# Expert weights packed into one transfer per expert, with a four-slot ring in SBUF

A Trainium2 kernel in raw Bass, reviewed for correctness before it was run.

## The reference

~~~python
import numpy as np
import jax
import jax.numpy as jnp
def _softmax(x, axis=-1):
    return jax.nn.softmax(x, axis=axis)
def _gelu(x):
    return jax.nn.gelu(x, approximate=True)
def _silu(x):
    return jax.nn.silu(x)
def _sigmoid(x):
    return jax.nn.sigmoid(x)
def _layernorm(x, axis=-1, eps=1e-05):
    m = jnp.mean(x, axis=axis, keepdims=True)
    v = jnp.var(x, axis=axis, keepdims=True)
    return (x - m) / jnp.sqrt(v + eps)
def _scatter_add(tgt, idx, src, axis=0):
    return tgt.at[idx].add(src)
def _segment_sum(src, seg, n):
    return jax.ops.segment_sum(src, seg, n)
kernel_name = 'mk_decoder_preln_d1_seqx_r8_d7824b'
def setup_inputs(seed: int=0):
    np.random.seed(seed)
    _w = jnp.asarray
    def _rec_inputs():
        import jax
        import jax.numpy as jnp
        _rk = jax.random.key(seed)
        x = -0.0002928 + 1 * jax.random.normal(jax.random.fold_in(_rk, 1), (16, 128, 128), jnp.float32)
        _lenS = 128 - jax.random.randint(jax.random.fold_in(_rk, 7), (16,), 0, max(1, 128 // 4) + 1, jnp.int32)
        _lenS2 = 128 - jax.random.randint(jax.random.fold_in(_rk, 8), (16,), 0, max(1, 128 // 4) + 1, jnp.int32)
        _ctx_1024P = jax.random.normal(jax.random.fold_in(_rk, 11), (16, 16, 128), jnp.float32)
        _ctx_1024c = jax.random.dirichlet(jax.random.fold_in(_rk, 511), 0.3 * jnp.ones((16,), jnp.float32), (16, 128))
        _ctx_1024t = jnp.einsum('bsk,bkd->bsd', _ctx_1024c, _ctx_1024P)
        _ctx_1024t = _ctx_1024t * jax.lax.rsqrt(jnp.mean(jnp.square(_ctx_1024t)) + 1e-12) * 0.953939
        ctx_1024 = -1.39393e-06 + 0.999914 * (_ctx_1024t + 0.3 * jax.random.normal(jax.random.fold_in(_rk, 611), (16, 128, 128), jnp.float32))
        return (x, ctx_1024)
    x, ctx_1024 = _rec_inputs()
    def _L0_attn_setup():
        import jax, jax.numpy as jnp
        import numpy as np
        B, S, IN_DIM, D_MODEL, NUM_HEADS = (4, 256, 128, 128, 16)
        HEAD_DIM = D_MODEL // NUM_HEADS
        CAUSAL = True
        NEG = -9000000000000000.0
        def _xavier(key, shape):
            fan_out, fan_in = shape
            limit = (6.0 / (fan_in + fan_out)) ** 0.5
            return jax.random.uniform(key, shape, jnp.float32, -limit, limit)
        key = jax.random.key(seed)
        ks = jax.random.split(key, 5)
        x = jax.random.normal(ks[0], (B, S, IN_DIM), jnp.float32)
        Wq = _xavier(ks[1], (D_MODEL, IN_DIM))
        Wk = _xavier(ks[2], (D_MODEL, IN_DIM))
        Wv = _xavier(ks[3], (D_MODEL, IN_DIM))
        Wo = _xavier(ks[4], (D_MODEL, D_MODEL))
        bq = jnp.zeros((D_MODEL,), jnp.float32)
        bk = jnp.zeros((D_MODEL,), jnp.float32)
        bv = jnp.zeros((D_MODEL,), jnp.float32)
        bo = jnp.zeros((D_MODEL,), jnp.float32)
        return {'x': x, 'Wq': Wq, 'bq': bq, 'Wk': Wk, 'bk': bk, 'Wv': Wv, 'bv': bv, 'Wo': Wo, 'bo': bo}
    _L0_attn_all = _L0_attn_setup()
    _L0_attn_in = {k: v for k, v in _L0_attn_all.items() if k in ('Wq', 'bq', 'Wk', 'bk', 'Wv', 'bv', 'Wo', 'bo')}
    del _L0_attn_all
    def _L0_xattn_setup():
        import jax, jax.numpy as jnp
        import numpy as np
        EMBED_PHI = 128
        EMBED_F = 128
        HIDDEN_F = 128
        N_HEADS = 16
        B, S = (2, 256)
        key = jax.random.key(seed)
        ks = jax.random.split(key, 9)
        sphi = 1.0 / np.sqrt(EMBED_PHI)
        sf = 1.0 / np.sqrt(EMBED_F)
        sh = 1.0 / np.sqrt(HIDDEN_F)
        return {'q': jax.random.normal(ks[0], (B, S, EMBED_PHI), jnp.float32), 'k': jax.random.normal(ks[1], (B, S, EMBED_PHI), jnp.float32), 'v': jax.random.normal(ks[2], (B, S, EMBED_F), jnp.float32), 'Wq': jax.random.normal(ks[3], (HIDDEN_F, EMBED_PHI), jnp.float32) * sphi, 'Wk': jax.random.normal(ks[4], (HIDDEN_F, EMBED_PHI), jnp.float32) * sphi, 'Wv': jax.random.normal(ks[5], (HIDDEN_F, EMBED_F), jnp.float32) * sf, 'bv': jax.random.normal(ks[6], (HIDDEN_F,), jnp.float32) * sf, 'Wo': jax.random.normal(ks[7], (EMBED_F, HIDDEN_F), jnp.float32) * sh, 'bo': jax.random.normal(ks[8], (EMBED_F,), jnp.float32) * sh}
    _L0_xattn_all = _L0_xattn_setup()
    _L0_xattn_in = {k: v for k, v in _L0_xattn_all.items() if k in ('Wq', 'Wk', 'Wv', 'bv', 'Wo', 'bo')}
    del _L0_xattn_all
    def _L0_ffn_setup():
        import jax, jax.numpy as jnp
        import numpy as np
        import math
        B, S, D = (4, 256, 128)
        E, DFF = (16, 256)
        CAP_FACTOR = 2.0
        ROUTER_HIDDEN = 128
        CAPACITY = int(math.ceil(S * CAP_FACTOR / E))
        key = jax.random.key(seed)
        ks = jax.random.split(key, 6)
        def uinit(k, shape, fan_in):
            bound = math.sqrt(3.0) * math.sqrt(1.0 / 3.0) / math.sqrt(fan_in)
            return jax.random.uniform(k, shape, jnp.float32, -bound, bound)
        return {'hidden_states': jax.random.normal(ks[0], (B, S, D), jnp.float32), 'router_w1': jax.random.normal(ks[1], (D, ROUTER_HIDDEN), jnp.float32) / math.sqrt(D), 'router_w2': jax.random.normal(ks[2], (ROUTER_HIDDEN, E), jnp.float32) / math.sqrt(ROUTER_HIDDEN), 'w1': uinit(ks[3], (E, D, DFF), D), 'w2': uinit(ks[4], (E, D, DFF), D), 'w3': uinit(ks[5], (E, DFF, D), DFF)}
    _L0_ffn_all = _L0_ffn_setup()
    _L0_ffn_in = {k: v for k, v in _L0_ffn_all.items() if k in ('router_w1', 'router_w2', 'w1', 'w2', 'w3')}
    del _L0_ffn_all
    return {'x': x, 'ctx_1024': ctx_1024, 'L0_attn_Wq': _L0_attn_in['Wq'], 'L0_attn_bq': _L0_attn_in['bq'], 'L0_attn_Wk': _L0_attn_in['Wk'], 'L0_attn_bk': _L0_attn_in['bk'], 'L0_attn_Wv': _L0_attn_in['Wv'], 'L0_attn_bv': _L0_attn_in['bv'], 'L0_attn_Wo': _L0_attn_in['Wo'], 'L0_attn_bo': _L0_attn_in['bo'], 'L0_xattn_Wq': _L0_xattn_in['Wq'], 'L0_xattn_Wk': _L0_xattn_in['Wk'], 'L0_xattn_Wv': _L0_xattn_in['Wv'], 'L0_xattn_bv': _L0_xattn_in['bv'], 'L0_xattn_Wo': _L0_xattn_in['Wo'], 'L0_xattn_bo': _L0_xattn_in['bo'], 'L0_ffn_router_w1': _L0_ffn_in['router_w1'], 'L0_ffn_router_w2': _L0_ffn_in['router_w2'], 'L0_ffn_w1': _L0_ffn_in['w1'], 'L0_ffn_w2': _L0_ffn_in['w2'], 'L0_ffn_w3': _L0_ffn_in['w3']}
def reference(x, ctx_1024, L0_attn_Wq, L0_attn_bq, L0_attn_Wk, L0_attn_bk, L0_attn_Wv, L0_attn_bv, L0_attn_Wo, L0_attn_bo, L0_xattn_Wq, L0_xattn_Wk, L0_xattn_Wv, L0_xattn_bv, L0_xattn_Wo, L0_xattn_bo, L0_ffn_router_w1, L0_ffn_router_w2, L0_ffn_w1, L0_ffn_w2, L0_ffn_w3):
    import jax
    import jax.numpy as jnp
    def _L0_attn_ref(x, Wq, bq, Wk, bk, Wv, bv, Wo, bo):
        import jax, jax.numpy as jnp
        import numpy as np
        B, S, IN_DIM, D_MODEL, NUM_HEADS = (4, 256, 128, 128, 16)
        HEAD_DIM = D_MODEL // NUM_HEADS
        CAUSAL = True
        NEG = -9000000000000000.0
        def _xavier(key, shape):
            fan_out, fan_in = shape
            limit = (6.0 / (fan_in + fan_out)) ** 0.5
            return jax.random.uniform(key, shape, jnp.float32, -limit, limit)
        batch, seq, _ = x.shape
        q = x @ Wq.T + bq
        k = x @ Wk.T + bk
        v = x @ Wv.T + bv
        def split(t):
            return t.reshape(batch, seq, NUM_HEADS, HEAD_DIM).transpose(0, 2, 1, 3)
        q, k, v = (split(q), split(k), split(v))
        scores = jnp.einsum('bhqd,bhkd->bhqk', q, k) / jnp.sqrt(jnp.float32(HEAD_DIM))
        if CAUSAL:
            mask = jnp.tril(jnp.ones((seq, seq), bool))
            scores = jnp.where(mask, scores, jnp.float32(NEG))
        attn = jax.nn.softmax(scores, axis=-1)
        out = jnp.einsum('bhqk,bhkd->bhqd', attn, v)
        out = out.transpose(0, 2, 1, 3).reshape(batch, seq, D_MODEL)
        return out @ Wo.T + bo
    def _L0_xattn_ref(q, k, v, Wq, Wk, Wv, bv, Wo, bo):
        import jax, jax.numpy as jnp
        import numpy as np
        EMBED_PHI = 128
        EMBED_F = 128
        HIDDEN_F = 128
        N_HEADS = 16
        B, S = (2, 256)
        Bq, Sq, _ = q.shape
        hd = HIDDEN_F // N_HEADS
        scale = 1.0 / np.sqrt(hd)
        qh = (q @ Wq.T).reshape(Bq, Sq, N_HEADS, hd).transpose(0, 2, 1, 3)
        kh = (k @ Wk.T).reshape(Bq, Sq, N_HEADS, hd).transpose(0, 2, 1, 3)
        vh = (v @ Wv.T + bv).reshape(Bq, Sq, N_HEADS, hd).transpose(0, 2, 1, 3)
        scores = jnp.einsum('bhsd,bhtd->bhst', qh, kh) * scale
        mask = jnp.triu(jnp.ones((Sq, Sq), dtype=bool), k=0).at[0, 0].set(False)
        scores = jnp.where(mask, -jnp.inf, scores)
        probs = jax.nn.softmax(scores, axis=-1)
        out = jnp.einsum('bhst,bhtd->bhsd', probs, vh)
        out = out.transpose(0, 2, 1, 3).reshape(Bq, Sq, HIDDEN_F)
        return out @ Wo.T + bo
    def _L0_ffn_ref(hidden_states, router_w1, router_w2, w1, w2, w3):
        import jax, jax.numpy as jnp
        import numpy as np
        import math
        B, S, D = (4, 256, 128)
        E, DFF = (16, 256)
        CAP_FACTOR = 2.0
        ROUTER_HIDDEN = 128
        CAPACITY = int(math.ceil(S * CAP_FACTOR / E))
        b, s, d = hidden_states.shape
        e = w1.shape[0]
        cap = CAPACITY
        router_logits = jax.nn.silu(hidden_states @ router_w1) @ router_w2
        expert_probs = jax.nn.softmax(router_logits.transpose(0, 2, 1), axis=-1)
        expert_weights, token_indices = jax.lax.top_k(expert_probs, cap)
        expert_weights = expert_weights / (expert_weights.sum(-1, keepdims=True) + 1e-09)
        expert_inputs = jax.vmap(lambda h, i: h[i])(hidden_states, token_indices)
        gate = jax.nn.silu(jnp.einsum('becd,edf->becf', expert_inputs, w1))
        value = jnp.einsum('becd,edf->becf', expert_inputs, w2)
        expert_out = jnp.einsum('becf,efd->becd', gate * value, w3)
        weighted = expert_out * expert_weights[..., None]
        def combine(idx, vals):
            return jnp.zeros((s, d), vals.dtype).at[idx.reshape(-1)].add(vals.reshape(-1, d))
        output = jax.vmap(combine)(token_indices, weighted)
        return output
    x = x + _L0_attn_ref(_layernorm(x, axis=-1), L0_attn_Wq, L0_attn_bq, L0_attn_Wk, L0_attn_bk, L0_attn_Wv, L0_attn_bv, L0_attn_Wo, L0_attn_bo)
    x = x + _L0_xattn_ref(_layernorm(x, axis=-1), ctx_1024, ctx_1024, L0_xattn_Wq, L0_xattn_Wk, L0_xattn_Wv, L0_xattn_bv, L0_xattn_Wo, L0_xattn_bo)
    x = x + _L0_ffn_ref(_layernorm(x, axis=-1), L0_ffn_router_w1, L0_ffn_router_w2, L0_ffn_w1, L0_ffn_w2, L0_ffn_w3)
    return x
_drawn_inputs = setup_inputs
def setup_inputs(seed=0):
    import zlib
    import numpy as np
    out = dict(_drawn_inputs(seed))
    spreads = {'L0_attn_bq': (0.0, 0.445),
     'L0_attn_bk': (0.0, 0.8),
     'L0_attn_bv': (0.0, 0.1),
     'L0_attn_bo': (0.0, 0.1)}
    factors = {'L0_ffn_router_w1': 8.0,
     'L0_ffn_router_w2': 8.0,
     'L0_ffn_w1': 8.0,
     'L0_ffn_w2': 8.0,
     'L0_ffn_w3': 8.0}
    for name, (base, spread) in spreads.items():
        noise = np.random.default_rng([zlib.crc32(name.encode()), seed]).standard_normal(out[name].shape)
        drawn = base * np.exp(spread * noise) if base else spread * noise
        out[name] = jnp.asarray(drawn.astype(out[name].dtype))
    for name, factor in factors.items():
        out[name] = (out[name] * factor).astype(out[name].dtype)
    return out
~~~

## The kernel before

This version passed the check below.

~~~python
import numpy as np
import concourse.bass as bass
from concourse import mybir
from contextlib import ExitStack
B, S, D = 16, 128, 128
H, HD = 16, 8
E, CAP, F = 16, 32, 256
HT = 4
NG = B // HT
MT = F // 128
EPS = 1e-5
MASKED = -1e30
RSQRT_MAGIC = 1597463007
NEWTON = 3
C_ID, C_HM, C_IOTA = 0, 128, 128 + H
C_END = C_IOTA + CAP
WQ, WK, WV, WO, XQ, XK, XV, XO, RW1 = range(9)
BV, BO, XBV, XBO = range(4)
def constants():
    c = np.zeros((128, C_END), np.float32)
    c[:, C_ID:C_ID + 128] = np.eye(128)
    p = np.arange(128)
    c[:, C_HM:C_HM + H] = (p[:, None] // HD == np.arange(H)) * np.float32(HD ** -0.5)
    c[:, C_IOTA:C_IOTA + CAP] = np.arange(CAP)
    own = np.zeros((128, HT), np.float32)
    own[p, (p // HD) % HT] = 1.0
    q, k = p[:, None], p[None, :]
    causal = np.where(k <= q, 0.0, MASKED)
    strict = np.where((k < q) | ((q == 0) & (k == 0)), 0.0, MASKED)
    return np.concatenate([c, own], 1), np.stack([np.eye(128), causal, strict], 1).astype(np.float32)
def decoder_kernel(nc, x, ctx_t, consts, masks, weights, bias_cols, bias_rows, rw2, w1, w2, w3, out):
    f32, bf16, i32 = mybir.dt.float32, mybir.dt.bfloat16, mybir.dt.int32
    ALU, ACT, AX = mybir.AluOpType, mybir.ActivationFunctionType, mybir.AxisListType
    ctx = ExitStack()
    with ctx:
        def sb(name, shape, dt=f32):
            return ctx.enter_context(nc.sbuf_tensor(name, shape, dt))
        def ps(name, shape):
            return ctx.enter_context(nc.psum_tensor(name, shape, f32))
        def sem(name):
            return ctx.enter_context(nc.semaphore(name))
        resid = sb("resid", [128, B, 128])
        kv = sb("kv", [128, 4 * B * 128])
        qt = kv[:, 0:2048].rearrange("p (b q) -> p b q", b=B)
        kt = kv[:, 2048:4096].rearrange("p (b k) -> p b k", b=B)
        vt = kv[:, 4096:6144].rearrange("p (b k) -> p b k", b=B)
        work = sb("work", [128, 8192])
        cst = sb("cst", [128, C_END + HT])
        maskf = sb("maskf", [128, 3, 128])
        ident = cst[:, C_ID:C_ID + 128]
        head_mask = cst[:, C_HM:C_HM + H]
        iota = cst[:, C_IOTA:C_IOTA + CAP]
        own = cst[:, C_END:C_END + HT]
        ident_b = sb("ident_b", [128, 128], bf16)
        mask_b = [sb(f"mask_b{i}", [128, HT, 128], bf16) for i in range(2)]
        wt = sb("wt", [128, 9, 128])
        wo_own = [sb(f"wo_own{i}", [128, HT, 128]) for i in range(2)]
        bcol = sb("bcol", [128, 2])
        brow = sb("brow", [128, 4, 128])
        rw2p = sb("rw2p", [128, 32])
        keys_bd = [work[:, 2048 * r:2048 * r + 2048].rearrange("p (h k) -> p h k", h=H) for r in range(2)]
        queries = [sb(f"queries{r}", [128, 128]) for r in range(2)]
        values = [sb(f"values{r}", [128, 128]) for r in range(2)]
        probs = [work[:, 4096 + 1024 * u:5120 + 1024 * u].rearrange("p (h k) -> p h k", h=8) for u in (0, 1)]
        probs_t = [work[:, 6144 + 512 * i:6656 + 512 * i] for i in range(4)]
        neg_max = [sb(f"neg_max{u}", [128, 8]) for u in range(2)]
        sums = [sb(f"sums{r}", [128, H]) for r in range(2)]
        rec_small = sb("rec_small", [128, H])
        rec = [sb(f"rec{r}", [128, HT, 4, 32]) for r in range(2)]
        rec_t = [sb(f"rec_t{r}", [128, HT, 128]) for r in range(2)]
        heads = [sb(f"heads{r}", [128, HT, 128]) for r in range(2)]
        bn6 = sb("bn6", [128, B, 6])
        mv = sb("mv", [128, B, 2])
        var = sb("var", [128, B])
        rs = sb("rs", [128, B])
        tmp = sb("tmp", [128, B])
        rsi = sb("rsi", [128, B], i32)
        normed4 = sb("normed4", [128, HT, 128])
        normed4_t = sb("normed4_t", [128, HT, 128])
        ctx4 = sb("ctx4", [128, HT, 128])
        hid = sb("hid", [128, HT, 128])
        hid_e = sb("hid_e", [128, HT, 128])
        lneg = sb("lneg", [128, 1])
        zsum = sb("zsum", [128, 1])
        probs_e = sb("probs_e", [128, 128])
        left = sb("left", [128, 128])
        top = sb("top", [128, CAP])
        tsum = sb("tsum", [128, 1])
        picked = sb("picked", [128, 128])
        place = sb("place", [128, 2, 128])
        ones = sb("ones", [128, 128])
        place_t = sb("place_t", [128, 2, 128])
        sel = [sb(f"sel{r}", [128, E, CAP]) for r in range(2)]
        selw = [sb(f"selw{r}", [128, E, CAP]) for r in range(2)]
        scatter = sb("scatter", [128, B, 4, 128])
        exp_in = kv[:, :].rearrange("p (e b c) -> p e b c", e=E, b=B)
        exp_out = work[:, :].rearrange("p (b m d) -> p b m d", b=B, m=4)
        exp_out_g = work[:, :].rearrange("p (g b m d) -> p g b m d", g=NG, b=HT, m=4)
        w1s = [sb(f"w1s{r}", [128, F]) for r in range(2)]
        w2s = [sb(f"w2s{r}", [128, F]) for r in range(2)]
        w3s = [sb(f"w3s{r}", [128, MT, 128]) for r in range(2)]
        gate_s = [sb(f"gate_s{m}", [128, 512]) for m in range(MT)]
        act_s = [sb(f"act_s{r}", [128, MT, 512]) for r in range(2)]
        y_s = [sb(f"y_s{r}", [128, NG, 128]) for r in range(2)]
        score_p = ps("score_p", [128, 4, HT, 128])
        turn_p = [ps(f"turn_p{i}", [128, HT, 128]) for i in range(2)]
        heads_p = ps("heads_p", [128, HT, 128])
        aux_p = ps("aux_p", [128, HT, 128])
        banks = [score_p[:, i] for i in range(4)] + [turn_p[0][:], turn_p[1][:], heads_p[:], aux_p[:]]
        s_x = sem("s_x")
        s_const = sem("s_const")
        s_ctx = sem("s_ctx")
        s_dve_const = sem("s_dve_const")
        s_pool_const = sem("s_pool_const")
        s_n4 = sem("s_n4")
        s_n4t = sem("s_n4t")
        s_n4c = sem("s_n4c")
        s_qp = sem("s_qp")
        s_kp = sem("s_kp")
        s_vp = sem("s_vp")
        s_qk_out = sem("s_qk_out")
        s_v_out = sem("s_v_out")
        s_biased = sem("s_biased")
        s_keys = sem("s_keys")
        s_q = sem("s_q")
        s_v = sem("s_v")
        s_scored = sem("s_scored")
        s_maxed = sem("s_maxed")
        s_exped = sem("s_exped")
        s_rec = sem("s_rec")
        s_rec_turned = sem("s_rec_turned")
        s_rec_copied = sem("s_rec_copied")
        s_turned = sem("s_turned")
        s_turn_copied = sem("s_turn_copied")
        s_mixed = sem("s_mixed")
        s_heads = sem("s_heads")
        s_projected = sem("s_projected")
        s_added = sem("s_added")
        s_r1 = sem("s_r1")
        s_r1e = sem("s_r1e")
        s_r1d = sem("s_r1d")
        s_r1s = sem("s_r1s")
        s_lg = sem("s_lg")
        s_lm = sem("s_lm")
        s_le = sem("s_le")
        s_place = sem("s_place")
        s_pt = sem("s_pt")
        s_pc = sem("s_pc")
        s_sel = sem("s_sel")
        s_selw = sem("s_selw")
        s_gat = sem("s_gat")
        s_gc = sem("s_gc")
        s_st = sem("s_st")
        s_sc = sem("s_sc")
        s_w = [sem(f"s_w{r}") for r in range(2)]
        s_gate = sem("s_gate")
        s_value = sem("s_value")
        s_silu = sem("s_silu")
        s_act = sem("s_act")
        s_y = sem("s_y")
        s_yc = sem("s_yc")
        s_yd = [sem(f"s_yd{r}") for r in range(2)]
        s_comb = sem("s_comb")
        s_fin = sem("s_fin")
        s_out = sem("s_out")
        CONSTS = 16 * 6
        block = ctx.enter_context(nc.Block())
        JOBS = 2 * B
        PREPS = JOBS // HT
        def at_least(n, least):
            return not isinstance(n, int) or n >= least
        def steps(engine, step, slot):
            step(0)
            with engine.Fori(1, 3) as k:
                step(k, SELF)
            step(3)
            step(4)
            with engine.Fori(5, 7) as k:
                step(k, CROSS)
            step(7)
            slot(JOBS, 0, k=PREPS)
            slot(JOBS + 1, 1, k=PREPS)
        SELF, CROSS = 0, 1
        PIECES = {SELF: (0, 1, 2, 3), CROSS: (2, 0, 1, 3)}
        def kind_of(n, kind):
            return kind if not isinstance(n, int) else SELF if n < B else CROSS
        @block.sync
        def _(sp):
            for g in range(NG):
                sp.dma_start(resid[:, HT * g:HT * g + HT, :],
                             x[HT * g:HT * g + HT].rearrange("b s d -> s b d")).then_inc(s_x, 16)
                if g == 0:
                    sp.dma_start(cst[:], consts).then_inc(s_const, 16)
                    sp.dma_start(wt[:], weights).then_inc(s_const, 16)
                    sp.dma_start(maskf[:], masks).then_inc(s_const, 16)
                    sp.dma_start(bcol[:], bias_cols).then_inc(s_const, 16)
                    sp.dma_start(brow[:], bias_rows).then_inc(s_const, 16)
            sp.wait_ge(s_pool_const, 1)
            sp.dma_start(rw2p[:, 0:E], rw2).then_inc(s_const, 16)
            sp.dma_start(ctx4[:], ctx_t[0]).then_inc(s_ctx, 16)
            with sp.Fori(1, NG) as g:
                sp.wait_ge(s_vp, g + NG)
                sp.dma_start(ctx4[:], ctx_t[g]).then_inc(s_ctx, 16)
            def load(e, r):
                sp.dma_start(w1s[r][:], w1[e]).then_inc(s_w[r], 16)
                sp.dma_start(w2s[r][:], w2[e]).then_inc(s_w[r], 16)
                sp.dma_start(w3s[r][:], w3[e].rearrange("(m p) d -> p m d", m=MT)).then_inc(s_w[r], 16)
            def spread(m, e4):
                e = m * 4 + e4
                sp.wait_ge(s_yc, e + 1)
                for b4 in range(HT):
                    dst = exp_out_g[CAP * e4:CAP * e4 + CAP, :, b4, m, :]
                    sp.dma_start(dst, y_s[e4 % 2][CAP * b4:CAP * b4 + CAP, :, :]).then_inc(s_yd[e4 % 2], 16)
            load(0, 0)
            load(1, 1)
            with sp.Fori(0, E // 4 - 1) as m:
                for e4 in range(4):
                    spread(m, e4)
                    load(m * 4 + e4 + 2, e4 % 2)
            for e4 in range(4):
                spread(E // 4 - 1, e4)
                if e4 < 2:
                    load(E - 2 + e4, e4 % 2)
            for g in range(NG):
                sp.wait_ge(s_fin, HT * (g + 1))
                sp.dma_start(out[HT * g:HT * g + HT].rearrange("b s d -> s b d"),
                             resid[:, HT * g:HT * g + HT, :]).then_inc(s_out, 16)
            sp.wait_ge(s_out, 16 * NG)
        @block.tensor
        def _(pe):
            pe.wait_ge(s_const, CONSTS)
            def piece(q, i, kind, bank):
                wq, wk, wv = (WQ, WK, WV) if kind == SELF else (XQ, XK, XV)
                source = normed4_t if kind == SELF else ctx4
                if i == 0:
                    pe.wait_ge(s_n4, q + 1)
                    for b in range(HT):
                        last = nc.tensor.transpose(bank[:, b, :], normed4[:, b, :], ident)
                    last.then_inc(s_n4t, 1)
                elif i == 1:
                    pe.wait_ge(s_n4c, q + 1)
                    nc.tensor.matmul(bank, wt[:, wq, :], normed4_t[:], start=True, stop=True).then_inc(s_qp, 1)
                elif i == 2:
                    if kind == CROSS:
                        pe.wait_ge(s_ctx, q * 16 - 16 * (NG - 1))
                    nc.tensor.matmul(bank, wt[:, wk, :], source[:], start=True, stop=True).then_inc(s_kp, 1)
                else:
                    for b in range(HT):
                        last = nc.tensor.matmul(bank[:, b, :], source[:, b, :], wt[:, wv, :], start=True, stop=True)
                    last.then_inc(s_vp, 1)
            for i in range(4):
                piece(0, i, SELF, banks[i])
            pe.wait_ge(s_dve_const, 1)
            def score(n, r, u, kind):
                if at_least(n, 1):
                    pe.wait_ge(s_exped, n * 2 + u - 1)
                elif u == 0:
                    pe.wait_ge(s_qk_out, 2)
                    pe.wait_ge(s_v_out, 1)
                if u == 0:
                    pe.wait_ge(s_keys, n + 1)
                    pe.wait_ge(s_q, n + 1)
                for i in (2 * u, 2 * u + 1):
                    nc.tensor.matmul(score_p[:, i], ident_b[:], mask_b[kind][:], start=True, stop=False)
                    last = nc.tensor.matmul(score_p[:, i], queries[r][:], keys_bd[r][:, HT * i:HT * i + HT, :],
                                            start=False, stop=True)
                last.then_inc(s_scored, 1)
            def turn(n, g):
                if g % 2 == 0:
                    pe.wait_ge(s_exped, n * 2 + g // 2 + 1)
                if at_least(n, 1) or g >= 2:
                    pe.wait_ge(s_turn_copied, n * 4 + g - 1)
                for j in range(HT):
                    last = nc.tensor.transpose(turn_p[g % 2][:, j, :], probs[g // 2][:, HT * (g % 2) + j, :], ident)
                last.then_inc(s_turned, 1)
            def mix(n, r, g):
                if g == 0:
                    pe.wait_ge(s_v, n + 1)
                    if at_least(n, 1):
                        pe.wait_ge(s_added, n)
                pe.wait_ge(s_turn_copied, n * 4 + g + 1)
                rows = slice(32 * g, 32 * g + 32)
                last = nc.tensor.matmul(heads_p[rows], values[r][:, rows], probs_t[g], start=True, stop=True)
                if g == 3:
                    last.then_inc(s_mixed, 1)
            def turn_rec(n, r, i, q, nth=None):
                pe.wait_ge(s_rec, n + 1)
                if isinstance(n, int) and n >= HT * (PREPS - 1):
                    pe.wait_ge(s_rec_copied, n)
                    i = None
                if i == 0:
                    pe.wait_ge(s_n4c, q + 1)
                elif i == 3:
                    pe.wait_ge(s_v_out, q + 1)
                elif i is not None:
                    pe.wait_ge(s_qk_out, q * 2 + nth)
                for j in range(HT):
                    last = nc.tensor.transpose(aux_p[:, j, :], rec[r][:, j].rearrange("p g w -> p (g w)"), ident)
                last.then_inc(s_rec_turned, 1)
            def project(n, r, kind):
                pe.wait_ge(s_heads, n + 1)
                for j in range(HT):
                    last = nc.tensor.matmul(heads_p[:, 0, :], heads[r][:, j, :], wo_own[kind][:, j, :],
                                            start=(j == 0), stop=(j == HT - 1))
                last.then_inc(s_projected, 1)
            def slot(n, b, kind=None, prep=None, k=None):
                r = b % 2
                has, has1, has2 = not isinstance(n, int) or n < JOBS, at_least(n, 1) and (not isinstance(n, int) or n <= JOBS), at_least(n, 2)
                if has:
                    score(n, r, 0, kind_of(n, kind))
                if has2:
                    project(n - 2, r, kind_of(n - 2 if isinstance(n, int) else n, kind))
                if has1:
                    turn(n - 1, 0)
                    turn(n - 1, 1)
                    mix(n - 1, 1 - r, 0)
                    if b == 0 or prep is None:
                        turn_rec(n - 1, 1 - r, 3, k)
                    else:
                        done = PIECES[prep[1]][:b]
                        turn_rec(n - 1, 1 - r, done[-1], k + 1, sum(i in (1, 2) for i in done))
                    mix(n - 1, 1 - r, 1)
                if has:
                    score(n, r, 1, kind_of(n, kind))
                if has1:
                    turn(n - 1, 2)
                    turn(n - 1, 3)
                    mix(n - 1, 1 - r, 2)
                if prep is not None:
                    if has1:
                        pe.wait_ge(s_rec_copied, n)
                    piece(prep[0], PIECES[prep[1]][b], prep[1], aux_p[:])
                if has1:
                    mix(n - 1, 1 - r, 3)
            def step(k, kind=None):
                for b in range(HT):
                    n = k * HT + b
                    prep = None if isinstance(k, int) and k == PREPS - 1 else (k + 1, kind_of((k + 1) * HT if isinstance(k, int) else k, kind))
                    slot(n, b, kind, prep, k)
            steps(pe, step, slot)
            pe.wait_ge(s_added, JOBS)
            with pe.Fori(0, NG) as g:
                pe.wait_ge(s_n4, g + PREPS + 1)
                for b in range(HT):
                    last = nc.tensor.transpose(banks[0][:, b, :], normed4[:, b, :], ident)
                last.then_inc(s_n4t, 1)
                pe.wait_ge(s_n4c, g + PREPS + 1)
                nc.tensor.matmul(banks[1], wt[:, RW1, :], normed4_t[:], start=True, stop=True).then_inc(s_r1, 1)
                pe.wait_ge(s_r1s, g + 1)
                for b in range(HT):
                    last = nc.tensor.matmul(banks[2][32 * b:32 * b + 32, 0, :], rw2p[:], hid[:, b, :], start=True, stop=True)
                last.then_inc(s_lg, 1)
                pe.wait_ge(s_place, g + 1)
                for i in range(2):
                    last = nc.tensor.transpose(banks[3][:, i, :], place[:, i, :], ident)
                last.then_inc(s_pt, 1)
                for b in range(HT):
                    pe.wait_ge(s_sel, g * HT + b + 1)
                    if b < 2:
                        pe.wait_ge(s_gc, g * HT)
                        pe.wait_ge(s_sc, g * HT)
                    else:
                        pe.wait_ge(s_gc, g * HT + b - 1)
                        pe.wait_ge(s_sc, g * HT + b - 1)
                    nc.tensor.matmul(banks[4 + b % 2], normed4[:, b, :], sel[b % 2][:], start=True, stop=True).then_inc(s_gat, 1)
                    pe.wait_ge(s_selw, g * HT + b + 1)
                    for m in range(4):
                        last = nc.tensor.transpose(banks[6 + b % 2][:, m, :], selw[b % 2][:, 4 * m:4 * m + 4, :], ident)
                    last.then_inc(s_st, 1)
            def gate_value(e, e4):
                r = e4 % 2
                pe.wait_ge(s_w[r], (e - e4) * 24 + 48 * (e4 // 2 + 1))
                for m in range(MT):
                    if not (isinstance(e, int) and e == 0):
                        pe.wait_ge(s_act, e * MT + m - 1)
                    cols = slice(128 * m, 128 * m + 128)
                    nc.tensor.matmul(banks[m], w1s[r][:, cols], exp_in[:, e], start=True, stop=True).then_inc(s_gate, 1)
                    nc.tensor.matmul(banks[2 + m], w2s[r][:, cols], exp_in[:, e], start=True, stop=True).then_inc(s_value, 1)
            def outputs(e, e4):
                r = e4 % 2
                pe.wait_ge(s_act, e * MT + MT)
                if not (isinstance(e, int) and e < 2):
                    pe.wait_ge(s_yc, e - 1)
                for g in range(NG):
                    for m in range(MT):
                        last = nc.tensor.matmul(banks[4 + r][:, g, :], act_s[r][:, m, 128 * g:128 * g + 128],
                                                w3s[r][:, m, :], start=(m == 0), stop=(m == MT - 1))
                last.then_inc(s_y, 1)
            pe.wait_ge(s_gc, B)
            gate_value(0, 0)
            for e4 in range(3):
                gate_value(e4 + 1, e4 + 1)
                outputs(e4, e4)
            with pe.Fori(1, E // 4) as m4:
                for e4 in range(4):
                    gate_value(m4 * 4 + e4, e4)
                    outputs(m4 * 4 + e4 - 1, (e4 + 3) % 4)
            outputs(E - 1, 3)
            for r in range(2):
                pe.wait_ge(s_yd[r], 16 * HT * E // 2)
            pe.wait_ge(s_sc, B)
            pe.wait_ge(s_act, E * MT)
            for b in range(B):
                if b >= 4:
                    pe.wait_ge(s_fin, b - 3)
                for m in range(4):
                    last = nc.tensor.matmul(banks[b % 4][:, 0, :], scatter[:, b, m, :], exp_out[:, b, m, :],
                                            start=(m == 0), stop=(m == 3))
                last.then_inc(s_comb, 1)
        @block.scalar
        def _(act):
            act.wait_ge(s_const, CONSTS)
            def piece(q, i, kind, bank):
                group = (q if kind == SELF else q - NG) * HT
                if i == 0:
                    act.wait_ge(s_n4t, q + 1)
                    if at_least(q, 1):
                        act.wait_ge(s_qp, q)
                        act.wait_ge(s_vp, q)
                    nc.scalar.copy(normed4_t[:], bank).then_inc(s_n4c, 1)
                elif i in (1, 2):
                    act.wait_ge((s_qp, s_kp)[i - 1], q + 1)
                    out = (qt, kt)[i - 1][:, bass.ds(group, HT), :]
                    if kind == SELF:
                        last = nc.scalar.activation(out, bank, ACT.Identity, bias=bcol[:, i - 1:i])
                    else:
                        last = nc.scalar.copy(out, bank)
                    last.then_inc(s_qk_out, 1)
            for i in range(3):
                piece(0, i, SELF, banks[i])
            def exps(n, r, u):
                act.wait_ge(s_maxed, n * 2 + u + 1)
                if at_least(n, 1):
                    act.wait_ge(s_turned, n * 4 + 2 * u - 2)
                if at_least(n, 2) and u == 0:
                    act.wait_ge(s_rec, n - 1)
                for h in range(8):
                    last = nc.scalar.activation(probs[u][:, h, :], score_p[:, 2 * u + h // HT, h % HT, :], ACT.Exp,
                                                bias=neg_max[u][:, h:h + 1], accum_out=sums[r][:, 8 * u + h:8 * u + h + 1])
                last.then_inc(s_exped, 1)
            def slot(n, b, kind=None, prep=None, k=None):
                if not isinstance(n, int) or n < JOBS:
                    exps(n, b % 2, 0)
                if at_least(n, 1) and (not isinstance(n, int) or n <= JOBS):
                    act.wait_ge(s_rec_turned, n)
                    if at_least(n, 3):
                        act.wait_ge(s_heads, n - 2)
                    nc.scalar.copy(rec_t[1 - b % 2][:], aux_p[:]).then_inc(s_rec_copied, 1)
                if not isinstance(n, int) or n < JOBS:
                    exps(n, b % 2, 1)
                    if prep is not None and b < 3:
                        piece(prep[0], PIECES[prep[1]][b], prep[1], aux_p[:])
            def step(k, kind=None):
                for b in range(HT):
                    prep = None if isinstance(k, int) and k == PREPS - 1 else (k + 1, kind_of((k + 1) * HT if isinstance(k, int) else k, kind))
                    slot(k * HT + b, b, kind, prep, k)
            steps(act, step, slot)
            with act.Fori(0, NG) as g:
                act.wait_ge(s_n4t, g + PREPS + 1)
                nc.scalar.copy(normed4_t[:], banks[0]).then_inc(s_n4c, 1)
                act.wait_ge(s_r1, g + 1)
                nc.scalar.activation(hid_e[:], banks[1], ACT.Exp, scale=-1.0).then_inc(s_r1e, 1)
                act.wait_ge(s_lm, g + 1)
                nc.scalar.activation(probs_e[:], banks[2][:, 0, :], ACT.Exp, bias=lneg[:], accum_out=zsum[:]).then_inc(s_le, 1)
                act.wait_ge(s_pt, g + 1)
                nc.scalar.copy(place_t[:], banks[3][:, 0:2, :]).then_inc(s_pc, 1)
                for b in range(HT):
                    act.wait_ge(s_gat, g * HT + b + 1)
                    nc.scalar.copy(exp_in[:, :, g * HT + b, :],
                                   banks[4 + b % 2].rearrange("p a b -> p (a b)").rearrange("p (e c) -> p e c", e=E)
                                   ).then_inc(s_gc, 1)
            def silu(e):
                for m in range(MT):
                    act.wait_ge(s_gate, e * MT + m + 1)
                    if not (isinstance(e, int) and e == 0):
                        act.wait_ge(s_act, e * MT + m - 1)
                    nc.scalar.activation(gate_s[m][:], banks[m], ACT.Silu).then_inc(s_silu, 1)
            def copy_out(e, e4):
                act.wait_ge(s_y, e + 1)
                if not (isinstance(e, int) and e < 2):
                    act.wait_ge(s_yd[e4 % 2], (e - e4) * 8 * HT + 16 * HT * (e4 // 2))
                nc.scalar.copy(y_s[e4 % 2][:], banks[4 + e4 % 2]).then_inc(s_yc, 1)
            silu(0)
            for e4 in range(3):
                silu(e4 + 1)
                copy_out(e4, e4)
            with act.Fori(1, E // 4) as m4:
                for e4 in range(4):
                    silu(m4 * 4 + e4)
                    if e4 == 0:
                        act.wait_ge(s_y, m4 * 4)
                        act.wait_ge(s_yd[1], m4 * 32 * HT - 16 * HT)
                        nc.scalar.copy(y_s[1][:], banks[5]).then_inc(s_yc, 1)
                    else:
                        copy_out(m4 * 4 + e4 - 1, e4 - 1)
            copy_out(E - 1, 3)
        @block.gpsimd
        def _(pool):
            nc.gpsimd.memset(rw2p[:], 0.0).then_inc(s_pool_const, 1)
            nc.gpsimd.memset(ones[:], 1.0).then_inc(s_pool_const, 1)
            def add_bias(q, kind):
                pool.wait_ge(s_n4, q + 1)
                group = resid[:, bass.ds((q if kind == SELF else q - NG) * HT, HT), :]
                row = brow[:, BO if kind == SELF else XBO, :].unsqueeze(1).broadcast_to([128, HT, 128])
                nc.gpsimd.tensor_tensor(group, group, row, ALU.add).then_inc(s_biased, 1)
            def fetch(n, r, kind, q=None):
                batch = n if kind == SELF else n - B
                if q is not None:
                    pool.wait_ge(s_qk_out, q * 2 + 2)
                if at_least(n, 2):
                    pool.wait_ge(s_scored, n * 2 - 2)
                nc.gpsimd.tensor_tensor(keys_bd[r], kt[:, batch, :].unsqueeze(1).broadcast_to([128, H, 128]),
                                        head_mask.unsqueeze(2).broadcast_to([128, H, 128]), ALU.mult
                                        ).then_inc(s_keys, 1)
                nc.gpsimd.tensor_copy(queries[r][:], qt[:, batch, :]).then_inc(s_q, 1)
            def fetch_values(n, r, kind, q=None):
                if q is not None:
                    pool.wait_ge(s_v_out, q + 1)
                if at_least(n, 2):
                    pool.wait_ge(s_mixed, n - 1)
                nc.gpsimd.tensor_copy(values[r][:], vt[:, n if kind == SELF else n - B, :]).then_inc(s_v, 1)
            pool.wait_ge(s_const, CONSTS)
            fetch(0, 0, SELF, 0)
            add_bias(0, SELF)
            def step(k, kind=None):
                last_step = isinstance(k, int) and k == PREPS - 1
                for b in range(HT):
                    n = k * HT + b
                    fetch_values(n, b % 2, kind_of(n, kind), k if b == 0 else None)
                    if not (last_step and b == 3):
                        fetch(n + 1, (b + 1) % 2, kind_of(n + 1 if isinstance(n, int) else n, kind), k + 1 if b == 3 else None)
                    if b == 2 and not last_step:
                        add_bias(k + 1, kind_of((k + 1) * HT if isinstance(k, int) else k, kind))
            def no_slot(n, b, k):
                pass
            steps(pool, step, no_slot)
            with pool.Fori(0, NG) as g:
                for b in range(HT):
                    pool.wait_ge(s_sel, g * HT + b + 1)
                    if b >= 2:
                        pool.wait_ge(s_st, g * HT + b - 1)
                    else:
                        pool.wait_ge(s_st, g * HT)
                    nc.gpsimd.tensor_tensor(selw[b % 2][:], sel[b % 2][:],
                                            place_t[:, 1, 32 * b:32 * b + E].unsqueeze(2).broadcast_to([128, E, CAP]),
                                            ALU.mult).then_inc(s_selw, 1)
        @block.vector
        def _(dve):
            def stats(first, col):
                for i in range(HT):
                    nc.vector.bn_stats(bn6[:, col + i, :], resid[:, first + i, :])
                dve.drain()
                for i in range(HT):
                    nc.vector.bn_aggr(mv[:, col + i, :], bn6[:, col + i, :])
            def rsqrt(cols):
                v, y, w, i = var[:, cols], rs[:, cols], tmp[:, cols], rsi[:, cols]
                dve.drain()
                nc.vector.tensor_scalar(v, mv[:, cols, 1], EPS, None, ALU.add)
                dve.drain()
                nc.vector.tensor_scalar(i, v.bitcast(i32), 1, None, ALU.logical_shift_right)
                dve.drain()
                nc.vector.tensor_scalar(y.bitcast(i32), i, -1.0, float(RSQRT_MAGIC), ALU.mult, ALU.add)
                for _ in range(NEWTON):
                    dve.drain()
                    nc.vector.tensor_tensor(w, y, y, ALU.mult)
                    dve.drain()
                    nc.vector.scalar_tensor_tensor(w, w, -0.5, v, ALU.mult, ALU.mult)
                    dve.drain()
                    nc.vector.scalar_tensor_tensor(y, w, 1.5, y, ALU.add, ALU.mult)
                dve.drain()
            def normalise(first, col, count):
                if not (isinstance(count, int) and count == 0):
                    dve.wait_ge(s_n4t, count)
                for b in range(HT):
                    last = nc.vector.tensor_scalar(normed4[:, b, :], resid[:, first + b, :], mv[:, bass.ds(col + b, 1), 0],
                                                   rs[:, bass.ds(col + b, 1)], ALU.subtract, ALU.mult)
                last.then_inc(s_n4, 1)
            dve.wait_ge(s_const, CONSTS)
            nc.vector.tensor_copy(ident_b[:], maskf[:, 0, :])
            for i in range(2):
                nc.vector.tensor_copy(mask_b[i][:], maskf[:, 1 + i, :].unsqueeze(1).broadcast_to([128, HT, 128]))
            for i, w in enumerate((WO, XO)):
                last = nc.vector.tensor_tensor(wo_own[i][:], wt[:, w, :].unsqueeze(1).broadcast_to([128, HT, 128]),
                                               own.unsqueeze(2).broadcast_to([128, HT, 128]), ALU.mult)
            last.then_inc(s_dve_const, 1)
            for g in range(NG):
                dve.wait_ge(s_x, g * 16 + 16)
                stats(g * HT, g * HT)
            rsqrt(slice(0, B))
            normalise(0, 0, 0)
            def values_out(q, kind, bank):
                dve.wait_ge(s_vp, q + 1)
                group = (q if kind == SELF else q - NG) * HT
                row = brow[:, BV if kind == SELF else XBV, :].unsqueeze(1).broadcast_to([128, HT, 128])
                return nc.vector.tensor_tensor(vt[:, bass.ds(group, HT), :], bank, row, ALU.add).then_inc(s_v_out, 1)
            values_out(0, SELF, banks[3])
            def maximum(n, u):
                dve.wait_ge(s_scored, n * 2 + u + 1)
                nc.vector.tensor_reduce(neg_max[u][:], score_p[:, 2 * u:2 * u + 2].rearrange("p a h k -> p (a h) k"),
                                        AX.X, ALU.max, negate=True).then_inc(s_maxed, 1)
            def copy_turned(n, g):
                dve.wait_ge(s_turned, n * 4 + g + 1)
                nc.vector.tensor_copy(probs_t[g], turn_p[g % 2][:].rearrange("p a b -> p (a b)")).then_inc(s_turn_copied, 1)
            def slot(n, b, kind=None, prep=None, k=None):
                r = b % 2
                has, has1, has2 = not isinstance(n, int) or n < JOBS, at_least(n, 1) and (not isinstance(n, int) or n <= JOBS), at_least(n, 2)
                if has:
                    maximum(n, 0)
                if has1:
                    dve.wait_ge(s_exped, n * 2)
                    nc.vector.reciprocal(rec_small[:], sums[1 - r][:])
                    dve.drain()
                    if at_least(n, 3):
                        dve.wait_ge(s_rec_turned, n - 2)
                    nc.vector.tensor_copy(rec[1 - r][:], rec_small[:].rearrange("p (g j) -> p j g", j=HT).unsqueeze(3)
                                          .broadcast_to([128, HT, 4, 32])).then_inc(s_rec, 1)
                if has2:
                    batch = n - 2 if kind_of(n - 2 if isinstance(n, int) else n, kind) == SELF else n - 2 - B
                    if b == 2:
                        dve.wait_ge(s_biased, k + 1)
                    dve.wait_ge(s_projected, n - 1)
                    nc.vector.tensor_tensor(resid[:, batch, :], heads_p[:, 0, :], resid[:, batch, :], ALU.add).then_inc(s_added, 1)
                if has1:
                    copy_turned(n - 1, 0)
                    copy_turned(n - 1, 1)
                if has:
                    maximum(n, 1)
                if has1:
                    copy_turned(n - 1, 2)
                    copy_turned(n - 1, 3)
                if prep is not None and b == 0 and prep[1] == SELF:
                    normalise(prep[0] * HT, prep[0] * HT, prep[0])
                if prep is not None and b == 3:
                    values_out(prep[0], prep[1], aux_p[:])
                if has1:
                    dve.wait_ge(s_rec_copied, n)
                    dve.wait_ge(s_mixed, n)
                    nc.vector.tensor_tensor(heads[1 - r][:], heads_p[:], rec_t[1 - r][:], ALU.mult).then_inc(s_heads, 1)
                if prep is not None and b == 0 and prep[1] == CROSS:
                    dve.drain()
                    stats((prep[0] - NG) * HT, 0)
                    rsqrt(slice(0, HT))
                    normalise((prep[0] - NG) * HT, 0, prep[0])
            def step(k, kind=None):
                for b in range(HT):
                    prep = None if isinstance(k, int) and k == PREPS - 1 else (k + 1, kind_of((k + 1) * HT if isinstance(k, int) else k, kind))
                    slot(k * HT + b, b, kind, prep, k)
            steps(dve, step, slot)
            dve.wait_ge(s_added, JOBS)
            dve.wait_ge(s_pool_const, 2)
            with dve.Fori(0, NG) as g:
                dve.wait_ge(s_gat, g * HT)
                stats(g * HT, 0)
                rsqrt(slice(0, HT))
                normalise(g * HT, 0, g + PREPS)
                dve.wait_ge(s_r1e, g + 1)
                nc.vector.tensor_scalar(hid_e[:], hid_e[:], 1.0, None, ALU.add).then_inc(s_r1d, 1)
                dve.wait_ge(s_r1d, g * 2 + 1)
                nc.vector.reciprocal(hid_e[:], hid_e[:]).then_inc(s_r1d, 1)
                dve.wait_ge(s_r1d, g * 2 + 2)
                nc.vector.tensor_tensor(hid[:], hid_e[:], banks[1], ALU.mult).then_inc(s_r1s, 1)
                dve.wait_ge(s_lg, g + 1)
                nc.vector.tensor_reduce(lneg[:], banks[2][:, 0, :], AX.X, ALU.max, negate=True).then_inc(s_lm, 1)
                dve.wait_ge(s_le, g + 1)
                nc.vector.tensor_copy(left[:], probs_e[:])
                for i in range(CAP // 8):
                    dve.drain()
                    nc.vector.max(top[:, 8 * i:8 * i + 8], left[:])
                    dve.drain()
                    nc.vector.match_replace(left[:], top[:, 8 * i:8 * i + 8], left[:], -1.0)
                dve.drain()
                nc.vector.tensor_scalar(picked[:], left[:], 0.0, None, ALU.is_lt)
                nc.vector.reduce_sum(tsum[:], top[:], AX.X)
                dve.drain()
                nc.vector.tensor_tensor_scan(left[:], ones[:], picked[:], 0.0, ALU.mult, ALU.add)
                nc.vector.scalar_tensor_tensor(tsum[:], zsum[:], 1e-9, tsum[:], ALU.mult, ALU.add)
                dve.drain()
                nc.vector.tensor_tensor(place[:, 0, :], left[:], picked[:], ALU.mult)
                nc.vector.reciprocal(tsum[:], tsum[:])
                dve.drain()
                nc.vector.tensor_scalar(place[:, 0, :], place[:, 0, :], -1.0, None, ALU.add)
                nc.vector.scalar_tensor_tensor(place[:, 1, :], probs_e[:], tsum[:, 0:1], picked[:], ALU.mult, ALU.mult).then_inc(s_place, 1)
                dve.wait_ge(s_pc, g + 1)
                def select(b):
                    if b >= 2:
                        dve.wait_ge(s_selw, g * HT + b - 1)
                        dve.wait_ge(s_gat, g * HT + b - 1)
                    else:
                        dve.wait_ge(s_selw, g * HT)
                        dve.wait_ge(s_gat, g * HT)
                    nc.vector.tensor_tensor(sel[b % 2][:], place_t[:, 0, 32 * b:32 * b + E].unsqueeze(2).broadcast_to([128, E, CAP]),
                                            iota.unsqueeze(1).broadcast_to([128, E, CAP]), ALU.is_equal).then_inc(s_sel, 1)
                def copy_scatter(b):
                    dve.wait_ge(s_st, g * HT + b + 1)
                    nc.vector.tensor_copy(scatter[:, g * HT + b, :, :], banks[6 + b % 2]).then_inc(s_sc, 1)
                select(0)
                select(1)
                copy_scatter(0)
                select(2)
                copy_scatter(1)
                select(3)
                copy_scatter(2)
                copy_scatter(3)
            def activate(e, r):
                for m in range(MT):
                    dve.wait_ge(s_silu, e * MT + m + 1)
                    dve.wait_ge(s_value, e * MT + m + 1)
                    if not (isinstance(e, int) and e < 2):
                        dve.wait_ge(s_y, e - 1)
                    nc.vector.tensor_tensor(act_s[r][:, m, :], gate_s[m][:], banks[2 + m].rearrange("p a b -> p (a b)"),
                                            ALU.mult).then_inc(s_act, 1)
            activate(0, 0)
            activate(1, 1)
            with dve.Fori(1, E // 2) as e2:
                for r in range(2):
                    activate(e2 * 2 + r, r)
            for b in range(B):
                dve.wait_ge(s_comb, b + 1)
                nc.vector.tensor_tensor(resid[:, b, :], banks[b % 4][:, 0, :], resid[:, b, :], ALU.add).then_inc(s_fin, 1)
def kernel(x, ctx_1024, L0_attn_Wq, L0_attn_bq, L0_attn_Wk, L0_attn_bk, L0_attn_Wv, L0_attn_bv, L0_attn_Wo, L0_attn_bo,
           L0_xattn_Wq, L0_xattn_Wk, L0_xattn_Wv, L0_xattn_bv, L0_xattn_Wo, L0_xattn_bo,
           L0_ffn_router_w1, L0_ffn_router_w2, L0_ffn_w1, L0_ffn_w2, L0_ffn_w3):
    import concourse.bacc as bacc
    from concourse.bass_utils import run_bass_kernel_spmd
    consts, masks = constants()
    square = [L0_attn_Wq, L0_attn_Wk, L0_attn_Wv, L0_attn_Wo, L0_xattn_Wq, L0_xattn_Wk, L0_xattn_Wv, L0_xattn_Wo]
    weights = np.stack([np.asarray(w).T for w in square] + [np.asarray(L0_ffn_router_w1)], 1)
    rows = np.stack([np.asarray(r) for r in (L0_attn_bv, L0_attn_bo, L0_xattn_bv, L0_xattn_bo)])
    arrays = {
        "x": np.asarray(x),
        "ctx_t": np.asarray(ctx_1024).reshape(NG, HT * S, D).transpose(0, 2, 1),
        "consts": consts,
        "masks": masks,
        "weights": weights,
        "bias_cols": np.stack([np.asarray(L0_attn_bq), np.asarray(L0_attn_bk)], 1),
        "bias_rows": np.broadcast_to(rows, (128, 4, 128)),
        "rw2": np.asarray(L0_ffn_router_w2),
        "w1": np.asarray(L0_ffn_w1),
        "w2": np.asarray(L0_ffn_w2),
        "w3": np.asarray(L0_ffn_w3),
    }
    arrays = {k: np.ascontiguousarray(v) for k, v in arrays.items()}
    nc = bacc.Bacc("TRN2", target_bir_lowering=False, num_devices=1)
    aps = {k: nc.dram_tensor(k, v.shape, mybir.dt.from_np(v.dtype), kind="ExternalInput").ap() for k, v in arrays.items()}
    out = nc.dram_tensor("out", (B, S, D), mybir.dt.float32, kind="ExternalOutput").ap()
    decoder_kernel(nc, **aps, out=out)
    return run_bass_kernel_spmd(nc, [arrays], core_ids=[0]).results[0]["out"]
~~~

## The change

The host packs each expert's `w1`, `w2` and a pre-arranged `w3` into one `[128, 768]` block, so a single DMA per expert replaces three. The kernel keeps four such blocks in SBUF (`ws`), each with its own semaphore, and loads four experts up front. A slot is refilled as soon as the output matmuls of the expert that used it have completed, ahead of the stores that spread that expert's result. This cuts the DMA count and lets weights arrive several experts early.

~~~diff
--- before.py
+++ after.py
@@ -27,9 +27,9 @@
     q, k = p[:, None], p[None, :]
     causal = np.where(k <= q, 0.0, MASKED)
     strict = np.where((k < q) | ((q == 0) & (k == 0)), 0.0, MASKED)
     return np.concatenate([c, own], 1), np.stack([np.eye(128), causal, strict], 1).astype(np.float32)
-def decoder_kernel(nc, x, ctx_t, consts, masks, weights, bias_cols, bias_rows, rw2, w1, w2, w3, out):
+def decoder_kernel(nc, x, ctx_t, consts, masks, weights, bias_cols, bias_rows, rw2, expert_w, out):
     f32, bf16, i32 = mybir.dt.float32, mybir.dt.bfloat16, mybir.dt.int32
     ALU, ACT, AX = mybir.AluOpType, mybir.ActivationFunctionType, mybir.AxisListType
     ctx = ExitStack()
     with ctx:
@@ -95,11 +95,12 @@
         scatter = sb("scatter", [128, B, 4, 128])
         exp_in = kv[:, :].rearrange("p (e b c) -> p e b c", e=E, b=B)
         exp_out = work[:, :].rearrange("p (b m d) -> p b m d", b=B, m=4)
         exp_out_g = work[:, :].rearrange("p (g b m d) -> p g b m d", g=NG, b=HT, m=4)
-        w1s = [sb(f"w1s{r}", [128, F]) for r in range(2)]
-        w2s = [sb(f"w2s{r}", [128, F]) for r in range(2)]
-        w3s = [sb(f"w3s{r}", [128, MT, 128]) for r in range(2)]
+        ws = [sb(f"ws{r}", [128, 3 * F]) for r in range(4)]
+        w1s = [w[:, 0:F] for w in ws]
+        w2s = [w[:, F:2 * F] for w in ws]
+        w3s = [w[:, 2 * F:3 * F].rearrange("p (m d) -> p m d", m=MT) for w in ws]
         gate_s = [sb(f"gate_s{m}", [128, 512]) for m in range(MT)]
         act_s = [sb(f"act_s{r}", [128, MT, 512]) for r in range(2)]
         y_s = [sb(f"y_s{r}", [128, NG, 128]) for r in range(2)]
         score_p = ps("score_p", [128, 4, HT, 128])
@@ -151,9 +152,9 @@
         s_gat = sem("s_gat")
         s_gc = sem("s_gc")
         s_st = sem("s_st")
         s_sc = sem("s_sc")
-        s_w = [sem(f"s_w{r}") for r in range(2)]
+        s_w = [sem(f"s_w{r}") for r in range(4)]
         s_gate = sem("s_gate")
         s_value = sem("s_value")
         s_silu = sem("s_silu")
         s_act = sem("s_act")
@@ -200,28 +201,24 @@
             sp.dma_start(ctx4[:], ctx_t[0]).then_inc(s_ctx, 16)
             with sp.Fori(1, NG) as g:
                 sp.wait_ge(s_vp, g + NG)
                 sp.dma_start(ctx4[:], ctx_t[g]).then_inc(s_ctx, 16)
-            def load(e, r):
-                sp.dma_start(w1s[r][:], w1[e]).then_inc(s_w[r], 16)
-                sp.dma_start(w2s[r][:], w2[e]).then_inc(s_w[r], 16)
-                sp.dma_start(w3s[r][:], w3[e].rearrange("(m p) d -> p m d", m=MT)).then_inc(s_w[r], 16)
+            def load(e, e4):
+                sp.dma_start(ws[e4][:], expert_w[e]).then_inc(s_w[e4], 16)
             def spread(m, e4):
-                e = m * 4 + e4
-                sp.wait_ge(s_yc, e + 1)
+                sp.wait_ge(s_yc, m * 4 + e4 + 1)
                 for b4 in range(HT):
                     dst = exp_out_g[CAP * e4:CAP * e4 + CAP, :, b4, m, :]
                     sp.dma_start(dst, y_s[e4 % 2][CAP * b4:CAP * b4 + CAP, :, :]).then_inc(s_yd[e4 % 2], 16)
-            load(0, 0)
-            load(1, 1)
+            for e4 in range(4):
+                load(e4, e4)
             with sp.Fori(0, E // 4 - 1) as m:
                 for e4 in range(4):
+                    sp.wait_ge(s_y, m * 4 + e4 + 1)
+                    load(m * 4 + e4 + 4, e4)
                     spread(m, e4)
-                    load(m * 4 + e4 + 2, e4 % 2)
             for e4 in range(4):
                 spread(E // 4 - 1, e4)
-                if e4 < 2:
-                    load(E - 2 + e4, e4 % 2)
             for g in range(NG):
                 sp.wait_ge(s_fin, HT * (g + 1))
                 sp.dma_start(out[HT * g:HT * g + HT].rearrange("b s d -> s b d"),
                              resid[:, HT * g:HT * g + HT, :]).then_inc(s_out, 16)
@@ -367,25 +364,24 @@
                     for m in range(4):
                         last = nc.tensor.transpose(banks[6 + b % 2][:, m, :], selw[b % 2][:, 4 * m:4 * m + 4, :], ident)
                     last.then_inc(s_st, 1)
             def gate_value(e, e4):
-                r = e4 % 2
-                pe.wait_ge(s_w[r], (e - e4) * 24 + 48 * (e4 // 2 + 1))
+                pe.wait_ge(s_w[e4], (e - e4) * 4 + 16)
                 for m in range(MT):
                     if not (isinstance(e, int) and e == 0):
                         pe.wait_ge(s_act, e * MT + m - 1)
                     cols = slice(128 * m, 128 * m + 128)
-                    nc.tensor.matmul(banks[m], w1s[r][:, cols], exp_in[:, e], start=True, stop=True).then_inc(s_gate, 1)
-                    nc.tensor.matmul(banks[2 + m], w2s[r][:, cols], exp_in[:, e], start=True, stop=True).then_inc(s_value, 1)
+                    nc.tensor.matmul(banks[m], w1s[e4][:, cols], exp_in[:, e], start=True, stop=True).then_inc(s_gate, 1)
+                    nc.tensor.matmul(banks[2 + m], w2s[e4][:, cols], exp_in[:, e], start=True, stop=True).then_inc(s_value, 1)
             def outputs(e, e4):
                 r = e4 % 2
                 pe.wait_ge(s_act, e * MT + MT)
                 if not (isinstance(e, int) and e < 2):
                     pe.wait_ge(s_yc, e - 1)
                 for g in range(NG):
                     for m in range(MT):
                         last = nc.tensor.matmul(banks[4 + r][:, g, :], act_s[r][:, m, 128 * g:128 * g + 128],
-                                                w3s[r][:, m, :], start=(m == 0), stop=(m == MT - 1))
+                                                w3s[e4][:, m, :], start=(m == 0), stop=(m == MT - 1))
                 last.then_inc(s_y, 1)
             pe.wait_ge(s_gc, B)
             gate_value(0, 0)
             for e4 in range(3):
@@ -725,8 +721,10 @@
     consts, masks = constants()
     square = [L0_attn_Wq, L0_attn_Wk, L0_attn_Wv, L0_attn_Wo, L0_xattn_Wq, L0_xattn_Wk, L0_xattn_Wv, L0_xattn_Wo]
     weights = np.stack([np.asarray(w).T for w in square] + [np.asarray(L0_ffn_router_w1)], 1)
     rows = np.stack([np.asarray(r) for r in (L0_attn_bv, L0_attn_bo, L0_xattn_bv, L0_xattn_bo)])
+    w3 = np.asarray(L0_ffn_w3).reshape(E, MT, 128, D).transpose(0, 2, 1, 3).reshape(E, 128, MT * D)
+    expert_w = np.concatenate([np.asarray(L0_ffn_w1), np.asarray(L0_ffn_w2), w3], 2)
     arrays = {
         "x": np.asarray(x),
         "ctx_t": np.asarray(ctx_1024).reshape(NG, HT * S, D).transpose(0, 2, 1),
         "consts": consts,
@@ -734,11 +732,9 @@
         "weights": weights,
         "bias_cols": np.stack([np.asarray(L0_attn_bq), np.asarray(L0_attn_bk)], 1),
         "bias_rows": np.broadcast_to(rows, (128, 4, 128)),
         "rw2": np.asarray(L0_ffn_router_w2),
-        "w1": np.asarray(L0_ffn_w1),
-        "w2": np.asarray(L0_ffn_w2),
-        "w3": np.asarray(L0_ffn_w3),
+        "expert_w": expert_w,
     }
     arrays = {k: np.ascontiguousarray(v) for k, v in arrays.items()}
     nc = bacc.Bacc("TRN2", target_bir_lowering=False, num_devices=1)
     aps = {k: nc.dram_tensor(k, v.shape, mybir.dt.from_np(v.dtype), kind="ExternalInput").ap() for k, v in arrays.items()}
~~~

## The check

The check is the build for the chip, then a run in the instruction-level simulator with its race detector on. The run must end, and the outputs must be finite and agree with the reference within bounds. The ways it can end:

A. it passes
B. a data race: two accesses to the same memory (SBUF, PSUM or DRAM) that nothing orders, a PSUM bank conflict among them
C. a semaphore race: a wait that different increments can meet, or an increment or clear that is not ordered with a wait and can change what the wait sees
D. deadlock or hang: instructions wait on each other for ever, whether the build finds the cycle, the simulator stops, or the run times out
E. NaN or inf turns up in an output or on the way
F. wrong values: finite, but they differ from the reference by more than the check allows
G. a read of memory that was never written or still holds another tile's data, or an access out of bounds
H. the build refuses the kernel: no space, an operand or instruction that the hardware rules do not allow, or a check of the builder such as low-precision accumulation
I. the chip stops the program with an error

## The review, before the run

The change touches the expert phase only: the `ws` slots, `s_w`, a new wait on `s_y` in the sync engine, and the host packing.

**Slot reuse (highest risk).** `load(m * 4 + e4 + 4, e4)` overwrites slot e4, which held expert e = 4m+e4. Its readers are `gate_value(e)` (w1, w2) and `outputs(e)` (w3), all on PE.
- The load follows `sp.wait_ge(s_y, m * 4 + e4 + 1)`. `s_y` reaches e+1 only when the last matmul of `outputs(e)` completes.
- The gate and value matmuls are also covered through `s_gate`/`s_value`, then `s_silu`, then `s_act`, which `outputs(e)` waits for.
- `gate_value(e+1)` runs before `outputs(e)` but uses another slot. Safe.

**Slot choice on PE.** In the loop, `outputs(m4 * 4 + e4 - 1, (e4 + 3) % 4)` gives slot 3 for expert 4·m4−1 and slots 0, 1, 2 for the next three. The prologue uses slots 0 to 2 and the tail uses `outputs(E - 1, 3)`. `act_s` and `banks[4 + r]` still use `r = e4 % 2`. Correct.

**`s_w` counts.** There is one DMA of 16 per expert on slot e4. The wait `(e - e4) * 4 + 16` equals 16·m+16: 16, 32, 48, 64 for m = 0 to 3. Load e+4 is issued only after `outputs(e)`, hence after PE passed its wait for load e. Two DMAs are therefore never in flight on one `s_w`, and no partial increments can meet the wait. The preloads cover experts 0–3 and the loop (m = 0 to 2) covers 4–15, so the largest index is 8+3+4 = 15.

**`s_y` as a new wait on SP.** Only PE increments it, in order, and it is never cleared. SP may find it already past the value, which is harmless.

**Deadlock.** At SP step e, `s_y ≥ e+1` needs, beside DVE's `s_act`, three things:
- load e+1, which PE needs before `outputs(e)`, was issued at step e−3 or up front;
- `s_yc ≥ e-1`, which is `copy_out(e-2)`;
- that copy needs the stores of `spread` for e−4, issued at an earlier step.

All are behind SP, so there is no cycle. The later `s_yc ≥ e+1` wait in `spread` needs stores of e−2, also issued already.

**Lost indirect ordering.** The old load of expert e followed `s_yc ≥ e-1`, so PE inherited that order through `s_w`. This place deserves the least trust, because prefetch lets PE run further ahead.
- Banks 0–3 have their own guard, `s_act ≥ e * MT + m - 1`, which is DVE's release of the same bank for expert e−1. It also covers the silu read through `s_silu`.
- Banks 4 and 5 have `pe.wait_ge(s_yc, e - 1)`.
- `act_s` has DVE's `s_y ≥ e-1`, and `gate_s` has ACT's `s_act` wait.
- `y_s` has `s_yd` at 128·m + 64·(e4//2), the exact total of earlier spreads of that parity.

None of them leaned on the weight load.

**`exp_out` in `work`.** The spreads keep their `s_yc` wait, and PE's final `s_yd` wait of 512 per parity still matches 8 spreads × 4 DMAs × 16.

**Host layout.** `reshape(E, MT, 128, D).transpose(0, 2, 1, 3)` puts w3[e, m·128+p, d] at row p, column m·128+d, as the old DMA rearrangement did. The concatenation on axis 2 gives (16, 128, 768). Columns 0–255, 256–511 and 512–767 match the views `w1s`, `w2s`, `w3s`. The keyword `expert_w` matches the array key.

**Space.** The slots take 4 × 3072 = 12288 bytes per partition instead of 6144. The total is about 188.6 thousand bytes, around 184 KiB; the Trainium skill's SBUF page gives about 208 KiB usable. About 60 semaphores are used, of the 256 on the core, of which some are reserved.

**Access patterns.** The views keep the partition in dim 0 with unit-step columns. Each DMA moves 128 rows of 3 KiB, all written before use.

**Numerics.** Values and order of arithmetic are unchanged, so there is no new route to NaN or drift.

Chances: A 94%, B 2%, C 1%, D 1%, E 0.2%, F 0.6%, G 0.2%, H 0.8%, I 0.2%.

Forecast: A

## The result

The version passed the check.

## Why

The version passed. The riskiest place is the refill of a weight slot, because the load now goes ahead of the spread and can no longer rely on the spread's wait on `s_yc`.

**Slot overwrite.** `load(m * 4 + e4 + 4, e4)` writes the block that expert e = 4m+e4 used. Only PE reads that block.
- `sp.wait_ge(s_y, m * 4 + e4 + 1)` asks for e+1 increments. `last.then_inc(s_y, 1)` sits on the final matmul of `outputs`, so count e+1 means the `w3s` reads of expert e are done.
- The gate and value matmuls of e come before that through `pe.wait_ge(s_act, e * MT + MT)`.
- Dropping the wait, or asking for one less, would let the DMA write the slot while PE may still read it, a data race.

**Slot index on PE.** `gate_value` and `outputs` take weights by `e4`, while `act_s[r]` and `banks[4 + r]` stay on parity. The loop call `outputs(m4 * 4 + e4 - 1, (e4 + 3) % 4)` gives slots 3, 0, 1, 2 for experts 4·m4−1 to 4·m4+2, which matches the loads. Leaving `w3s[r]` in place would have given experts 2 and 3 the slots of experts 0 and 1.

**Counts on `s_w`.** Each slot gets one increment of 16 per expert. `(e - e4) * 4 + 16` is 16, 32, 48, 64 over the four groups. The loads are 4 up front plus 3 trips of 4, which is 16, four per semaphore. The old wait began at 48 and rose by 96 per group, so keeping it would have hung PE. A slot's next load is issued only after PE passed the wait for the previous one, so two loads never share a semaphore in flight.

**Cycle through SP.** SP now stops on `s_y` before each of the first twelve spreads.
- PE runs `gate_value(e+1)` before `outputs(e)`, and load e+1 was issued at step e−3 or up front.
- `outputs(e)` also waits `s_yc` ≥ e−1, which needs `copy_out(e-2)`, and that needs the stores of e−4, which are earlier in SP's order.
- The spread of e needs `copy_out(e)`. For e below 15 ACT runs `silu(e+1)` first, which from SP again needs load e+1; the copy itself also needs the stores of e−2.

Every load or store that these waits depend on comes earlier in SP's order. With two slots instead of four, load e+2 would be issued at step e, as in the version before, which issued it after the spread; a two-slot ring with the load ahead of the spread was not run.

**Order no longer inherited.** Before, the load of e followed `s_yc` ≥ e−1, and PE inherited that through `s_w`. Now, from expert 4 on, it follows `s_y` ≥ e−3 and, through the spread issued before it, `s_yc` ≥ e−4. The remaining guards are direct: `s_act` ≥ 2e+m−1 for banks 0–3, `s_yc` ≥ e−1 for banks 4 and 5, DVE's `s_y` ≥ e−1 for `act_s`, ACT's `s_act` ≥ 2e+m−1 for `gate_s`, and `s_yd` for `y_s`.

**Packing.** The host transpose puts w3[e, m·128+p, d] at row p, column m·128+d of the last 256 columns, which is what the removed DMA rearrangement produced. A plain reshape to (E, 128, 256) would have built and given wrong values.

**What is not settled.** One passing run does not show which of these guards is needed; no run with a part left out is shown. Whether the packed loads or the earlier prefetch save time is not run.

## On a chip

The pass does not show real DMA timing or whether the single 3 KiB-per-row load is faster than three smaller ones; nothing shown measures this kernel on a chip. The arrival side of the slot protocol should carry over, since each load is waited for at its full count on its own slot's semaphore, the condition that the Trainium skill, "DMA: Bandwidth & Descriptors", gives for all data having landed. The refill side rests on `s_y` sitting on the last output matmul itself: the Trainium skill, "PSUM — Partial Sum Buffer", states that an update attached to an engine instruction fires on its completion and that matmuls complete in program order.

## The review in hindsight

The forecast was right. The deciding step was the one on lost indirect ordering: the review saw that the old load of expert e followed `s_yc` ≥ e−1, then asked which buffers had relied on that, and found for each a direct wait that survives the change. The second deciding step was tracing `s_y` to the last matmul of `outputs` and tying the earlier gate and value reads to it through `s_act`.

The deadlock section has one small gap. For the `s_yc ≥ e+1` wait in `spread` it names only the stores of e−2. For e below 15 ACT also runs `silu(e+1)` before `copy_out(e)`, so that wait needs `gate_value(e+1)` and load e+1 as well. The first bullet of the same section already shows load e+1 was issued at step e−3 or up front, so the conclusion stands.

## What to carry to other kernels

When a load is moved ahead of the wait it used to follow, find every reader of the buffer it overwrites, on every engine, and check that the new wait is met only after all of them have completed. Then list every buffer that may have been protected only through the old, later load, and find a direct wait for each. When a ring grows, recheck separately which indices follow the new depth and which stay on the old parity, and recompute the semaphore totals per slot.
